# A change to a kernel

A Trainium2 kernel in raw Bass. Each change is traced through the code before it is run; then its result is given, and at the end why.

## The inputs

From the reference program:

~~~python
kernel_name = 'mk_seq_preln_d1_jaxref_r4_6215c9'
~~~

The reference program's inputs, by name, type and shape:

~~~text
L0_attn_x: float32 [8, 1024, 256]
L0_attn_in_proj_w: float32 [1024, 256]
L0_attn_conv_w: float32 [512, 512, 4]
L0_attn_conv_b: float32 [512]
L0_attn_dt_w: float32 [512, 512]
L0_attn_dt_b: float32 [512]
L0_attn_A_log: float32 [512, 16]
L0_attn_D: float32 [512]
L0_attn_B_w: float32 [16, 512]
L0_attn_C_w: float32 [16, 512]
L0_attn_out_w: float32 [256, 512]
L0_ffn_gate_w: float32 [8, 256]
L0_ffn_w_gate: float32 [8, 256, 352]
L0_ffn_w_up: float32 [8, 256, 352]
L0_ffn_w_down: float32 [8, 352, 256]
L0_ffn_sw_gate: float32 [256, 352]
L0_ffn_sw_up: float32 [256, 352]
L0_ffn_sw_down: float32 [352, 256]
L0_ffn_shared_gate_w: float32 [1, 256]
~~~

## The kernel

This version passes the check below. Parts that the changes do not touch are left out, as marked.

~~~python
from contextlib import ExitStack
import concourse.bass as bass
from concourse import mybir
F32 = mybir.dt.float32
F32R = mybir.dt.float32r
I32 = mybir.dt.int32
U32 = mybir.dt.uint32
ALU = mybir.AluOpType
ACT = mybir.ActivationFunctionType
AX = mybir.AxisListType
BATCH, SEQ, DM = 8, 1024, 256
DI, NS, TAPS = 512, 16, 4
EXPERTS, HID = 8, 352
TOK = BATCH * SEQ
P = 128
TC = 256
CHUNKS = TOK // TC
PER_SEQ = SEQ // TC
NT = TC // P
KM = DM // P
KD = DI // P
FFNS = EXPERTS + 1
HB = 3
HROWS = [P, P, HID - 2 * P]
UNITS = HB
PICKS = 2
TILE = TC
CAP = TOK + TILE
TILES = TOK * PICKS // TILE + EXPERTS
XG_ROWS = EXPERTS * CAP + TILE
OUT_ROWS = TOK + TILE
HALO = TAPS - 1
NEAR = 4
PIECES = NS // NEAR
THRING = 2 * HB
VRING = 8
RING = 4
V_BANKS = 3
MUL_LEAD, DECAY_LEAD = 5, 3
PASSES = [(0, 0), (0, 1), (1, 0)]
BY_POOL = [0, 2, 4, 6, 8, 10, 12]
ROW = DM + 4
ID_COL, W_COL = DM, DM + 1
LN_EPS, STATE_EPS, DT_MIN, CLIP = 1e-5, 1e-6, 1e-4, 5.0
CLIP_EXP = 0.006737946999085467
EVACS, PROJ_USES, POST_USES = 4, 8, 6
HEAD = 1
class Chunk:
    def __init__(self, quad, pos):
        self.quad, self.pos = quad, pos
        self.par = pos % 2
        self.pair = quad * 2 + pos // 2
        self.index = quad * 4 + pos
    def plus(self, n):
        k = self.pos + n
        return Chunk(self.quad + k // 4, k % 4)
    def fixed(self):
        return isinstance(self.index, int)
def wait(eng, sem, value):
    if not isinstance(value, int) or value > 0:
        eng.wait_ge(sem, value)
GU_SLOT, GATE_SLOT, GATED_SLOT = [11, 12, 14], [12, 13, 15], [13, 14, 15]
MIX_SLOT = 1
CONV_SLOT, Z_SLOT = [0, 1, 3, 4], [9, 10]
def pool_products(n):
    return sum(1 for m in BY_POOL if m < n)
def dve_products(n):
    return n - pool_products(n)
def units_of(slot, slots):
    return [u for u in range(UNITS) if slots[u] == slot]
def build(nc, x, wx, wconv, wz, wdt, wbc, wout, conv_b, dt_b, d_skip, a_log, wgate, wgu, wd, out):
    x_v = x.rearrange("(c k p) d -> c p k d", p=P, k=NT)
    out_v = out[0:TOK, :].rearrange("(c k p) d -> c p k d", p=P, k=NT)
    xg = nc.dram_tensor("x_by_expert", [XG_ROWS, ROW], F32, kind="Internal").ap()
    b_scratch = nc.dram_tensor("b_scratch", [2, 2 * NS, TC], F32, kind="Internal").ap()
    ctx = ExitStack()
    with ctx:
        def sb(name, shape, dt=F32):
            return ctx.enter_context(nc.sbuf_tensor(name, shape, dt))
        def sem(name):
            return ctx.enter_context(nc.semaphore(name))
# ... lines 82 to 182 left out
        banks = [ctx.enter_context(nc.psum_tensor(f"bank{i}", [P, 512], F32)) for i in range(8)]
        tr_bank, pr_bank, o_bank, v_bank = banks[0:2], banks[2:4], banks[4], banks[5:8]
        def gu_bank(c, u, tiled):
            return v_bank[(c.par + u) % 2] if tiled else pr_bank[1] if u == 1 else o_bank
        def dn_bank(tiled):
            return v_bank[2] if tiled else pr_bank[0]
        def units_out(c, u):
            return c.index * UNITS + u + 1 + 1 + HEAD
# ... lines 191 to 268 left out
        RSTD_STEPS = 4
        NORM_STEPS = NT + NT - 1
        POST_STEPS = 1 + NT + (NT - 1) + (NT - 1) + NT + 2
        EARLY_LOADS, SMALL_LOADS = 7, 4
        def v_slot(c, n, h):
            return v_bank[(halves(c, n) + h) % V_BANKS]
        def halves(c, n):
            return (c.index * NS + n) * 2
        def products(c, n):
            return c.index * len(BY_POOL) + pool_products(n), (c.index * dve_products(NS) + dve_products(n)) * 2
        def kept(c, n):
            before_c = c.quad * 3 + min(c.pos, 3)
            return before_c * len(BY_POOL) + pool_products(n), (before_c * dve_products(NS) + dve_products(n)) * 2
        def before(c, n, h):
            k = halves(c, n) + h - V_BANKS
            return None if k < 0 else (Chunk(0, 0).plus(k // (2 * NS)), k // 2 % NS, k % 2)
        def hid_slot(c, u):
            return (u + c.par * UNITS) % THRING
        def run(body):
# ... lines 288 to 301 left out
            for pos in range(4):
                body.tile(Chunk(0, pos), False)
            for t in range(4, TILES):
                body.tile(c0.plus(t), t == TILES - 1)
        def counted(t):
            return Chunk(t.quad + CHUNKS // 4, t.pos)
        def late_of(post):
            return None if not post or (post.fixed() and post.index == 0) else post.plus(-1)
        LAST = Chunk(0, 0).plus(CHUNKS - 1)
        class Phases:
            def before_tiles(self):
                pass
        block = ctx.enter_context(nc.Block())
        @block.sync
        def _(sp):
            def sp_wait(sem_, value):
                wait(sp, sem_, value)
                sp.sem_inc(sp_settled, 1)
            def load_x(c):
                sp_wait(pr_ready, c.plus(-2).index * PROJ_USES + 1)
                sp.dma_start(x_in[c.par][:, :, :], x_v[c.index, :, :, :]).then_inc(x_loaded[c.par], 16)
            def load_res(c):
                sp_wait(x1_stored[c.par], c.pair * 16 + 16)
                sp.dma_start(x1[c.par][:, :, :], x_v[c.index, :, :, :]).then_inc(res_loaded, 16)
# ... lines 326 to 348 left out
            def store(c):
                sp_wait(mix_done, c.index + 1 + HEAD)
                sp.dma_start(out_v[c.index, :, :, :], x1[c.par][:, :, :]).then_inc(x1_stored[c.par], 16)
            class Body(Phases):
                eng = sp
                def start(self):
# ... lines 355 to 376 left out
                    for p in range(PIECES - 1):
                        load_c(Chunk(0, 0), p)
                def __call__(self, scan, post, proj, norm):
                    if norm:
                        load_x(norm)
                    if scan:
                        load_c(scan, PIECES - 1)
# ... lines 384 to 395 left out
                def before_tiles(self):
                    store(LAST)
                    sp.wait_ge(tab_ready, 1)
                    for e in range(EXPERTS):
                        row = sp.value_load(tab_zero[0:1, e:e + 1], min_val=0, max_val=XG_ROWS - TILE)
                        sp.dma_start(xg_rows(row), zeros[:, :, :]).then_inc(zero_done, 16)
                    sp.wait_ge(zero_done, 16 * EXPERTS)
                    for i in range(2):
                        sp.wait_ge(scat_done[i], CHUNKS // 2 * PICKS * NT * 16 + 16)
                    self.load_tokens(Chunk(0, 0))
                def load_tokens(self, t):
                    row = sp.value_load(tab[0:1, 1, bass.ds(t.index, 1)], min_val=0, max_val=XG_ROWS - TILE)
                    sp_wait(o_ready, POST_USES * CHUNKS + t.index - 1)
                    sp_wait(ids_ready, t.index - 1)
                    sp.dma_start(xt[t.par], xg_rows(row)).then_inc(xt_loaded[t.par], 16)
# ... lines 411 to 420 left out
            def xg_rows(row):
                return xg[bass.ds(row, TILE), :].rearrange("(k p) d -> p k d", p=P)
# ... lines 423 to 426 left out
        def _(pe):
            mm = nc.tensor.matmul
            def transposes(bank, tiles):
                for n, tile in enumerate(tiles):
                    last = nc.tensor.transpose(bank[:, n * P:(n + 1) * P], tile, ident[:, :])
                return last
            def proj_norm(c):
                pe.wait_ge(xn_ready, c.index * NT + NT)
                wait(pe, zs_done, c.index * NT - 1)
                transposes(pr_bank[0], [x_in[c.par][:, k, b * P:(b + 1) * P] for b in range(KM) for k in range(NT)]) \
                    .then_inc(pr_ready, 1)
# ... lines 438 to 477 left out
            def skip(c):
                wait(pe, y_ready, c.index * NT)
                for k in range(NT):
                    for b in range(KD):
                        mm(tr_bank[k][:, b * P:(b + 1) * P], uT[c.par][:, b, k * P:(k + 1) * P], diag_d[:, b, :],
                           start=(b == 0), stop=False, skip_group_check=True)
            def state_transpose(c, n):
                by_pool, by_dve = products(c, n + 1)
                if n in BY_POOL:
                    pe.wait_ge(pool_product, by_pool)
                else:
                    pe.wait_ge(dve_product, by_dve)
                for k in range(NT):
                    for b in range(KD):
                        last = mm(tr_bank[k][:, b * P:(b + 1) * P], v[n % VRING][:, b, k * P:(k + 1) * P], ident[:, :],
                                  is_transpose=True, start=False, stop=(n == NS - 1), skip_group_check=True)
                last.then_inc(tr_ready, 1)
            def post_y(c, h):
                pe.wait_ge(y_ready, c.index * NT + NT)
                wait(pe, o_free, c.index * POST_USES + h + HEAD)
                if h == 0:
                    pe.wait_ge(h_ready, units_out(c.plus(-1), 2))
                transposes(o_bank, [y_tok[:, k, b * P:(b + 1) * P]
                                    for b in (2 * h, 2 * h + 1) for k in range(NT)]).then_inc(o_ready, 1)
# ... lines 502 to 508 left out
            def post_norm(c):
                pe.wait_ge(xn2_ready, c.index * NT + NT)
                pe.wait_ge(o_free, c.index * POST_USES + 3 + HEAD)
                transposes(o_bank, [xn2[c.par][:, k, b * P:(b + 1) * P] for b in range(KM) for k in range(NT)]) \
                    .then_inc(o_ready, 1)
# ... lines 514 to 521 left out
            def post_rank(c):
                pe.wait_ge(hot_ready, c.index + 1)
                pe.wait_ge(o_free, c.index * POST_USES + 5 + HEAD)
                mm(o_bank[:, 0:(NT + 1) * EXPERTS], ones[0:1, :],
                   base[0:1, :].unsqueeze(1).to_broadcast([1, NT + 1, EXPERTS]), start=True, stop=False,
                   skip_group_check=True)
                for n in range(PICKS):
                    mm(o_bank[:, 0:NT * EXPERTS], upper[:, :], hot[:, n, :, :], start=False, stop=False,
                       skip_group_check=True)
                for n in range(PICKS):
                    for b in range(NT):
                        later = NT - b
                        last = mm(o_bank[:, (b + 1) * EXPERTS:(NT + 1) * EXPERTS], ones[:, :],
                                  hot[:, n, b, :].unsqueeze(1).to_broadcast([P, later, EXPERTS]), start=False,
                                  stop=(n == PICKS - 1 and b == NT - 1), skip_group_check=True)
                last.then_inc(o_ready, 1)
            def gate_up(c, u, w, xT, tiled):
                bank = gu_bank(c, u, tiled)
                if tiled:
                    pe.wait_ge(h_ready, c.index * UNITS + u + HEAD)
                elif u == 0:
                    pe.wait_ge(o_free, (c.index + 1) * POST_USES + HEAD)
                elif u == 1:
                    pe.wait_ge(zs_done, (min(c.index + 3, CHUNKS) if c.fixed() else c.index + 3) * NT)
                else:
                    pe.wait_ge(h_ready, units_out(c, 0))
                rows = HROWS[u]
                for g in range(2):
                    col = g * HID + u * P
                    for b in range(KM):
                        last = mm(bank[0:rows, g * TC:(g + 1) * TC], w[:, b, col:col + rows], xT[:, b, :],
                                  start=(b == 0), stop=(b == KM - 1))
                last.then_inc(gu_ready, 1)
            def shared_down(c):
                if c.fixed() and c.index + 4 > CHUNKS:
                    pe.wait_ge(zs_done, CHUNKS * NT)
                else:
                    pe.wait_ge(xn_low, c.index + 4)
                down(c, w_dn, False)
            def down(c, w, tiled):
                pe.wait_ge(h_ready, c.index * UNITS + HB + 1 + HEAD)
                pe.wait_ge(mix_done, c.index + HEAD)
                for k in range(NT):
                    for m in range(HB):
                        rows = HROWS[m]
                        last = mm(dn_bank(tiled)[:, k * DM:(k + 1) * DM],
                                  hid[0:rows, hid_slot(c, m), k * P:(k + 1) * P], w[0:rows, m, :],
                                  start=(m == 0), stop=(m == HB - 1))
                last.then_inc(dn_ready, 1)
            def tile_transpose(t):
                pe.wait_ge(xt_loaded[t.par], t.pair * 16 + 16)
                pe.wait_ge(o_free, CHUNKS * POST_USES + t.index + HEAD)
                transposes(o_bank, [xt[t.par][:, k, b * P:(b + 1) * P] for b in range(KM) for k in range(NT)]) \
                    .then_inc(o_ready, 1)
            def project(c, slot):
                if slot in CONV_SLOT:
                    n = CONV_SLOT.index(slot)
                    proj_conv(c, n // 2, n % 2)
                if slot == 5:
                    proj_bc(c)
                if slot in (6, 7):
                    proj_dt(c, slot - 6)
                if slot in Z_SLOT:
                    proj_z(c, Z_SLOT.index(slot))
            class Body(Phases):
                eng = pe
                def start(self):
                    pe.sem_inc(dn_ready, 1 + HEAD)
                    pe.wait_ge(x_part_loaded, 16)
                    for t in range(TAPS):
                        pe.wait_ge(tap_loaded[t], 16)
                        for b in range(KM):
                            n = t * KM + b
                            if n == TAPS * KM - 1:
                                pe.wait_ge(pool_const, 11)
                                pe.wait_ge(comp_done, 2 + 1)
                                pe.wait_ge(low_done, 2 + 1)
                                proj_norm(Chunk(0, 0))
                            for m in range(KD):
                                last = mm(banks[n][:, :], raw_x[:, m, b * P:(b + 1) * P],
                                          raw_conv[:, m, t, :], start=(m == 0), stop=(m == KD - 1))
                            last.then_inc(comp_mm, 1)
                    pe.wait_ge(comp_done, TAPS * KM)
                    pe.wait_ge(low_done, TAPS * KM)
                    pe.wait_ge(dve_const, 1)
                    pe.wait_ge(w_early, 16 * EARLY_LOADS)
                    for slot in range(NS):
                        project(Chunk(0, 0), slot)
                    proj_norm(Chunk(0, 1))
                def __call__(self, scan, post, proj, norm):
                    for slot in range(NS):
                        if slot == 0 and post:
                            state_transpose(post, NS - 2)
                            state_transpose(post, NS - 1)
                        if slot == 0 and late_of(post):
                            shared_down(late_of(post))
                        if post and slot in (1, 2):
                            post_y(post, slot - 1)
                        if slot == 2 and scan:
                            skip(scan)
                        if slot > 1 and scan:
                            state_transpose(scan, slot - 2)
                        if post and slot == 3:
                            post_out(post)
                        if post and slot == 8:
                            post_route(post)
                        if post and slot == 10:
                            post_rank(post)
                        if proj:
                            project(proj, slot)
                        if post and slot == 6:
                            post_norm(post)
                        if norm and slot == 13:
                            proj_norm(norm)
                        if post:
                            for u in units_of(slot, GU_SLOT):
                                gate_up(post, u, w_gu, xn2T, False)
                def before_tiles(self):
                    shared_down(LAST)
                    tile_transpose(Chunk(0, 0))
                def tile(self, t, last):
                    c = counted(t)
                    pe.wait_ge(o_free, CHUNKS * POST_USES + t.index + 1 + HEAD)
                    pe.wait_ge(gu_loaded[t.par], t.pair * 16 + 16)
                    gate_up(c, 0, t_gu[t.par], xtT[t.par], True)
                    if not last:
                        tile_transpose(t.plus(1))
                    gate_up(c, 1, t_gu[t.par], xtT[t.par], True)
                    if not (t.fixed() and t.index == 0):
                        self.tile_down(t.plus(-1))
                    gate_up(c, 2, t_gu[t.par], xtT[t.par], True)
                    if last:
                        self.tile_down(t)
                def tile_down(self, t):
                    pe.wait_ge(dn_loaded[t.par], t.pair * 16 + 16)
                    down(counted(t), t_dn[t.par], True)
            run(Body())
        @block.scalar
        def _(act):
            af = nc.scalar.activation
            def decays(c, n):
                if n == 0:
                    act.wait_ge(dt_ready, c.index * NT + NT)
                wait(act, half_ready, halves(c, n - RING + 1))
                for b in range(KD):
                    last = af(da[n % RING][:, b, :], dt[c.par][:, b, :], ACT.Exp, scale=neg_a[:, b, n:n + 1])
                last.then_inc(da_ready, 1)
            def bank_free(c, n, h):
                if n in BY_POOL:
                    act.wait_ge(half_ready, halves(c, n) + h + 1)
                elif c.pos != 3:
                    act.wait_ge(dve_kept, kept(c, n)[1] + h + 1)
                else:
                    act.wait_ge(dve_product, products(c, n)[1] + h + 1)
            def add_eps(c, n, h):
                act.wait_ge(v_mul, c.index * NS + n + 1)
                last = before(c, n, h)
                if last:
                    bank_free(*last)
                af(v_slot(c, n, h)[:, :], v[n % VRING][:, 2 * h:2 * h + 2, :].rearrange("p b t -> p (b t)"), ACT.Identity,
                   bias=eps_col[:, 0:1]).then_inc(v_ready, 1)
            def keep_last(c, n):
                act.wait_ge(half_ready, halves(c, n + 1))
                af(carry[:, n, :], v[n % VRING][:, :, TC - 1], ACT.Copy).then_inc(carry_done, 1)
            def normed(dst, src, scale, shift, ready):
                for k in range(NT):
                    af(dst[:, k, 0:DM], src[:, k, :], ACT.Identity, scale=scale[:, k:k + 1],
                       bias=shift[:, k:k + 1]).then_inc(ready, 1)
            def norm_apply(c):
                act.wait_ge(p_rstd_ready, (c.index + 1) * RSTD_STEPS)
                normed(x_in[c.par], x_in[c.par], p_rstd, p_shift, xn_ready)
            def take_normed(c):
                act.wait_ge(pr_ready, c.index * PROJ_USES + 1)
                wait(act, xn_low, c.index)
                for part in xnT:
                    tail = part[:, :, TC:TC + HALO] if c.pos else halo_zero[:, :, :]
                    af(part[:, :, 0:HALO], tail, ACT.Copy).then_inc(halo_done, 1)
                act.wait_ge(halo_done, c.index * 2 + 2)
                af(xnT[0][:, :, HALO:HALO + TC], pr_bank[0][:, :].rearrange("p (b t) -> p b t", b=KM), ACT.Copy) \
                    .then_inc(evac, 1)
            def project(c, slot):
                done = c.index * PROJ_USES
                if slot in (2, 5):
                    h = slot // 3
                    act.wait_ge(pr_ready, done + 2 + h)
                    for j in range(2):
                        b = 2 * h + j
                        last = af(uT[c.par][:, b, :], pr_bank[1 - h][:, j * TC:(j + 1) * TC], ACT.Identity,
                                  bias=vec[:, 0, b:b + 1])
                    last.then_inc(evac, 1)
                if slot in (7, 8):
                    h = slot - 7
                    act.wait_ge(pr_ready, done + 5 + h)
                    for j in range(2):
                        b = 2 * h + j
                        block_ = pr_bank[h][:, j * TC:(j + 1) * TC]
                        last = af(block_, block_, ACT.Tanh, scale=0.5, bias=half_b[:, b:b + 1])
                    last.then_inc(sig_ready, 1)
                if slot == 6:
                    act.wait_ge(pr_ready, done + 4)
                    wait(act, b_written, c.index * 16)
                    af(b_row[:, :], pr_bank[1][0:2 * NS, 0:TC], ACT.Copy).then_inc(evac, 1)
                    act.wait_ge(evac, (c.index + 1) * EVACS)
                    act.sem_inc(b_ready, 1)
                if slot in (10, 11):
                    k = slot - 10
                    act.wait_ge(pr_ready, done + 7 + k)
                    wait(act, y_ready, c.index * NT - NT)
                    af(zs[c.par][:, k, :], pr_bank[k][:, :], ACT.Tanh, scale=0.5).then_inc(zt_ready, 1)
            def finish(c, slot):
                if slot in (1, 2):
                    h = slot - 1
                    act.wait_ge(o_ready, c.index * POST_USES + h + 1)
                    af(yT[:, 2 * h:2 * h + 2, :], o_bank[:, :].rearrange("p (b t) -> p b t", b=2), ACT.Copy) \
                        .then_inc(o_free, 1)
                if slot == 6:
                    act.wait_ge(o_rstd_ready, (c.index + 1) * RSTD_STEPS)
                    act.wait_ge(scat_done[c.par], c.pair * PICKS * NT * 16 + 16)
                    normed(xn2[c.par], x1[c.par], o_rstd, o_shift, xn2_ready)
                if slot == 7:
                    act.wait_ge(o_ready, c.index * POST_USES + 4)
                    af(xn2T[:, :, :], o_bank[:, :].rearrange("p (b t) -> p b t", b=KM), ACT.Copy).then_inc(o_free, 1)
                if slot == 10:
                    act.wait_ge(top_ready, c.index + 1)
                    wait(act, second_done, c.index)
                    for k in range(NT):
                        af(r_exp[:, 0, k:k + 1], top[:, k, 0:1], ACT.Exp, scale=-1.0, bias=top[:, k, 1:2])
                    act.wait_ge(lg_done, c.index + 1)
                    af(r_exp[:, 1, :], lg_shared[:, :], ACT.Exp, scale=-1.0).then_inc(r_exp_ready, 1)
                    act.wait_ge(r_exp_ready, c.index + 1)
                    af(r_den[:, :, :], r_exp[:, :, :], ACT.Identity, scale=2.0, bias=two_col[:, 0:1]) \
                        .then_inc(r_den_ready, 1)
                if slot == 11:
                    wait(act, token_done, c.index)
                    af(xn2[c.par][:, :, ID_COL].bitcast(U32), token_f[:, :], ACT.Copy).then_inc(id_ready, 1)
                    act.wait_ge(id_ready, c.index + 1)
                    af(token_f[:, :], token_f[:, :], ACT.Identity, bias=chunk_col[:, 0:1]).then_inc(token_done, 1)
                if slot == 12:
                    act.wait_ge(dest_f_ready, c.index + 1)
                    af(dest[c.par][:, :], dest_f[:, :], ACT.Copy).then_inc(dest_ready, 1)
            def gate(c, u, tiled):
                rows = HROWS[u]
                bank = gu_bank(c, u, tiled)
                act.wait_ge(gu_ready, c.index * UNITS + u + 1)
                act.wait_ge(dn_ready, c.index + HEAD)
                af(hid[0:rows, hid_slot(c, u), :], bank[0:rows, 0:TC], ACT.Tanh, scale=0.5).then_inc(th_ready, 1)
            class Body(Phases):
                eng = act
                def start(self):
                    act.wait_ge(w_small, 16 * SMALL_LOADS)
                    af(a_exp[:, :, :], a_raw[:, :, :], ACT.Exp).then_inc(a_exp_done, 1)
                    for n in range(TAPS * KM):
                        if n == TAPS:
                            norm_apply(Chunk(0, 0))
                        if n < TAPS * KM - 1:
                            act.wait_ge(comp_mm, n + 1)
                        if n == TAPS * KM - 1:
                            act.wait_ge(pool_const, 11)
                            take_normed(Chunk(0, 0))
                            act.wait_ge(comp_mm, n + 1)
                        af(w_conv[0][:, n // KM, n % KM, :], banks[n][:, :], ACT.Copy).then_inc(comp_done, 1)
                    act.wait_ge(w_early, 16 * EARLY_LOADS)
                    af(w_z[0][:, :, :], raw_z, ACT.Copy).then_inc(comp_done, 1)
                    act.wait_ge(dve_const, 3)
                    norm_apply(Chunk(0, 1))
                    for slot in range(NS):
                        project(Chunk(0, 0), slot)
                        if slot == 8:
                            decays(Chunk(0, 0), 0)
                    add_eps(Chunk(0, 0), 0, 0)
                    add_eps(Chunk(0, 0), 0, 1)
                    decays(Chunk(0, 0), 1)
                    add_eps(Chunk(0, 0), 1, 0)
                    decays(Chunk(0, 0), 2)
                    take_normed(Chunk(0, 1))
                def __call__(self, scan, post, proj, norm):
                    def ahead(n):
                        return (None, 0) if not scan else (scan, n) if n < NS else (proj, n - NS)
                    for slot in range(NS):
                        c, n = ahead(slot + DECAY_LEAD)
                        if c:
                            decays(c, n)
                        c, n = ahead(slot + 1)
                        if c:
                            add_eps(c, n, 1)
                        if norm and slot == 2:
                            norm_apply(norm)
                        if proj:
                            project(proj, slot)
                        if post:
                            finish(post, slot)
                        if post:
                            for u in units_of(slot, GATE_SLOT):
                                gate(post, u, False)
                        if norm and slot == 14:
                            take_normed(norm)
                        if scan and slot in BY_POOL and scan.pos != 3:
                            keep_last(scan, slot)
                        c, n = ahead(slot + 2)
                        if c:
                            add_eps(c, n, 0)
                def before_tiles(self):
                    self.turned(Chunk(0, 0))
                def turned(self, t):
                    act.wait_ge(o_ready, CHUNKS * POST_USES + t.index + 1)
                    af(xtT[t.par], o_bank[:, :].rearrange("p (b t) -> p b t", b=KM), ACT.Copy).then_inc(o_free, 1)
                def tile(self, t, last):
                    c = counted(t)
                    gate(c, 0, True)
                    if not last:
                        self.turned(t.plus(1))
                    gate(c, 1, True)
                    if not (t.fixed() and t.index == 0):
                        self.tile_out(t.plus(-1))
                    gate(c, 2, True)
                    if last:
                        self.tile_out(t)
                def tile_out(self, t):
                    act.wait_ge(dn_ready, counted(t).index + 2 + HEAD)
                    if not (t.fixed() and t.pair == 0):
                        act.wait_ge(sent[t.par], t.pair * NT * 16)
                    act.wait_ge(ids_ready, t.index + 1)
                    for k in range(NT):
                        last = af(yt[t.par][:, k, :], dn_bank(True)[:, k * DM:(k + 1) * DM], ACT.Copy,
                                  scale=wts[t.pos][:, k:k + 1])
                    last.then_inc(yt_ready, 1)
                    act.wait_ge(yt_ready, t.index + 1)
                    act.sem_inc(mix_done, 1)
            run(Body())
        @block.gpsimd
        def _(pool):
            def dt_times_u(c):
                if c.fixed() and c.index == 0:
                    pool.wait_ge(dtu_ready, 1)
                    return
                pool.wait_ge(dt_ready, c.index * 2 + 2)
                wait(pool, v_mul, c.index * NS)
                nc.gpsimd.tensor_tensor(out=dtu[:, :, :], in0=dt[c.par][:, :, :], in1=uT[c.par][:, :, :],
                                        op=ALU.mult).then_inc(dtu_ready, 1)
                pool.wait_ge(dtu_ready, c.index + 1)
            def c_times_state(c, n):
                pool.wait_ge(half_ready, halves(c, n + 1))
                if c.pos != 3:
                    pool.wait_ge(carry_done, kept(c, n + 1)[0])
                pool.wait_ge(c_loaded[n // NEAR], c.index * 16 + 16)
                row = c_all[n // NEAR][:, n % NEAR:n % NEAR + 1, :].to_broadcast([P, KD, TC])
                s = v[n % VRING][:, :, :]
                nc.gpsimd.tensor_tensor(out=s, in0=s, in1=row, op=ALU.mult).then_inc(pool_product, 1)
            def b_times_dtu(c, n):
                piece = n // NEAR
                if n == 0:
                    dt_times_u(c)
                if n % NEAR == 0:
                    pool.wait_ge(b_loaded[piece % 2], (c.index * 2 + piece // 2 + 1) * 16)
                wait(pool, tr_ready, c.index * NS + n - VRING + 1)
                row = b_all[piece % 2][:, n % NEAR:n % NEAR + 1, :].to_broadcast([P, KD, TC])
                nc.gpsimd.tensor_tensor(out=v[n % VRING][:, :, :], in0=dtu[:, :, :], in1=row, op=ALU.mult) \
                    .then_inc(v_mul, 1)
            def rstd(out, var, mv, shift, ready, done, c):
                pool.wait_ge(ready, c.index + 1)
                nc.gpsimd.tensor_tensor(out=var[:, :], in0=mv[:, :, 1], in1=ln_eps[:, :], op=ALU.add) \
                    .then_inc(done, 1)
                pool.wait_ge(done, c.index * RSTD_STEPS + 1)
                nc.gpsimd.tensor_tensor(out=out[:, :], in0=var[:, :], in1=neg_half[:, :], op=ALU.pow) \
                    .then_inc(done, 1)
                pool.wait_ge(done, c.index * RSTD_STEPS + 2)
                nc.gpsimd.tensor_tensor(out=shift[:, :], in0=mv[:, :, 0], in1=out[:, :], op=ALU.mult) \
                    .then_inc(done, 1)
                pool.wait_ge(done, c.index * RSTD_STEPS + 3)
                nc.gpsimd.tensor_tensor(out=shift[:, :], in0=shift[:, :], in1=minus_one[:, :], op=ALU.mult) \
                    .then_inc(done, 1)
            def second_weight(c):
                pool.wait_ge(scat_done[c.par], c.pair * PICKS * NT * 16 + 16 + NT * 16)
                w = xn2[c.par][:, :, W_COL]
                nc.gpsimd.tensor_tensor(out=w, in0=w, in1=r_exp[:, 0, :], op=ALU.mult).then_inc(second_done, 1)
            def scatter(c, n):
                if n == 0:
                    pool.wait_ge(dest_ready, c.index + 1)
                    pool.wait_ge(id_ready, c.index + 1)
                else:
                    pool.wait_ge(second_done, c.index + 1)
                pool.sem_inc(pool_settled, 1)
                for k in range(NT):
                    m = n * NT + k
# ... lines 906 to 908 left out
            class Body(Phases):
                eng = pool
                def start(self):
# ... lines 912 to 948 left out
                    for n in range(MUL_LEAD):
                        b_times_dtu(Chunk(0, 0), n)
                def __call__(self, scan, post, proj, norm):
                    for slot in range(NS):
                        if scan and slot - 1 in BY_POOL:
                            c_times_state(scan, slot - 1)
                        if post and slot == 5:
                            rstd(o_rstd, o_var, o_mv, o_shift, o_var_ready, o_rstd_ready, post)
                        if norm and slot == 1:
                            rstd(p_rstd, p_var, p_mv, p_shift, p_var_ready, p_rstd_ready, norm)
                        if post and slot == 13:
                            scatter(post, 0)
# ... lines 961 to 968 left out
                def before_tiles(self):
                    for i in range(2):
                        pool.wait_ge(x1_stored[i], 16 * (CHUNKS // 2) + 16)
                    pool.wait_ge(dump_zero, 16 * NT)
                def tile(self, t, last):
                    if not (t.fixed() and t.index == 0):
                        self.send(t.plus(-1))
                    if last:
                        self.send(t)
# ... lines 978 to 991 left out
        def _(dve):
            vec_e = nc.vector
            def settle():
                dve.sem_inc(settled, 1)
            class Steps:
                def __init__(self, sem_, per, c):
                    self.sem, self.per, self.c, self.k = sem_, per, c, 0
                def did(self, ins):
                    self.k += 1
                    ins.then_inc(self.sem, 1)
                def sync(self):
                    dve.wait_ge(self.sem, self.c.index * self.per + self.k)
# ... lines 1004 to 1012 left out
            def norm_stats(c):
                dve.wait_ge(x_loaded[c.par], c.pair * 16 + 16)
                wait(dve, xn_ready, c.index * NT)
                stats(c, x_in[c.par], p_st, p_mv, Steps(norm_step, NORM_STEPS, c), p_var_ready, p_rstd_ready)
            def low_normed(c):
                dve.wait_ge(evac, c.index * EVACS + 1)
                vec_e.tensor_tensor(out=xnT[1][:, :, HALO:HALO + TC],
                                    in0=pr_bank[0][:, :].rearrange("p (b t) -> p b t", b=KM),
                                    in1=xnT[0][:, :, HALO:HALO + TC], op=ALU.subtract).then_inc(xn_low, 1)
# ... lines 1022 to 1027 left out
            def proj_gate(c, k):
                dve.wait_ge(zt_ready, c.index * NT + k + 1)
                g = zs[c.par][:, k, :]
                vec_e.scalar_tensor_tensor(out=g, in0=g, scalar=1.0, in1=pr_bank[k][:, :], op0=ALU.add,
                                           op1=ALU.mult).then_inc(zs_done, 1)
            def scans(c, n, flag):
                if n % 2 == 0:
                    with dve.If(flag > 0):
                        dve.wait_ge(da_ready, c.index * NS + n + 2)
                        pair = room[:, VRING + n % RING:VRING + n % RING + 2, :, :]
                        vec_e.tensor_scalar_max(pair, pair, CLIP_EXP).then_inc(clip_done, 1)
                        dve.wait_ge(clip_done, c.index * (NS // 2) + n // 2 + 1)
                        settle()
                dve.wait_ge(da_ready, c.index * NS + n + 1)
                by_pool, by_dve = kept(c.plus(-1), n + 1)
                if c.pos and n in BY_POOL:
                    dve.wait_ge(carry_done, by_pool)
                if c.pos and n not in BY_POOL:
                    dve.wait_ge(dve_kept, by_dve)
                for h in range(2):
                    dve.wait_ge(v_ready, halves(c, n) + h + 1)
                    for j in range(2):
                        b = 2 * h + j
                        init = carry[:, n, b:b + 1] if c.pos else 0.0
                        p = v_slot(c, n, h)[:, j * TC:(j + 1) * TC]
                        s = v[n % VRING][:, b, :] if n in BY_POOL else p
                        last = vec_e.tensor_tensor_scan(s, da[n % RING][:, b, :], p, init, ALU.mult, ALU.add)
                    last.then_inc(half_ready, 1)
            def c_times_state(c, n):
                dve.wait_ge(c_loaded[n // NEAR], c.index * 16 + 16)
                row = c_all[n // NEAR][:, n % NEAR:n % NEAR + 1, :].to_broadcast([P, 2, TC])
                for h in range(2):
                    dve.wait_ge(half_ready, halves(c, n) + h + 1)
                    vec_e.tensor_tensor(out=v[n % VRING][:, 2 * h:2 * h + 2, :],
                                        in0=v_slot(c, n, h)[:, :].rearrange("p (j t) -> p j t", j=2), in1=row,
                                        op=ALU.mult).then_inc(dve_product, 1)
                    last = v_slot(c, n, h)[:, :].rearrange("p (j t) -> p j t", j=2)[:, :, TC - 1]
                    if c.pos != 3:
                        vec_e.tensor_copy(carry[:, n, 2 * h:2 * h + 2], last).then_inc(dve_kept, 1)
# ... lines 1067 to 1073 left out
            def finish(c, slot, step):
                if slot == 0:
                    post_gate(c)
                if slot == 4:
                    dve.wait_ge(o_ready, c.index * POST_USES + 3)
                    dve.wait_ge(res_loaded, c.index * 16 + 16)
                    r = x1[c.par][:, :, :].rearrange("p k d -> p (k d)")
                    step.did(vec_e.tensor_tensor(out=r, in0=o_bank[:, :], in1=r, op=ALU.add))
                    step.sync()
                    dve.sem_inc(o_free, 1)
                    stats(c, x1[c.par], o_st, o_mv, step, o_var_ready, o_rstd_ready)
                if slot == 9:
                    dve.wait_ge(o_ready, c.index * POST_USES + 5)
                    settle()
                    lg = o_bank[:, 0:NT * FFNS].rearrange("p (k e) -> p k e", k=NT)
                    for k in range(NT - 1):
                        step.did(vec_e.max(top[:, k, :], lg[:, k, 0:EXPERTS]))
                    vec_e.max(top[:, NT - 1, :], lg[:, NT - 1, 0:EXPERTS]).then_inc(top_ready, 1)
                    wait(dve, r_exp_ready, c.index)
                    vec_e.tensor_copy(lg_shared[:, :], lg[:, :, EXPERTS]).then_inc(lg_done, 1)
                    dve.wait_ge(top_ready, c.index + 1)
                    settle()
                    for k in range(NT):
                        step.did(vec_e.max_index(top_i[:, k, :], top[:, k, :], lg[:, k, 0:EXPERTS]))
                    step.sync()
                    full = [P, PICKS, NT, EXPERTS]
                    vec_e.tensor_tensor(
                        out=hot[:, :, :, :],
                        in0=o_bank[:, NT * FFNS:NT * FFNS + EXPERTS].unsqueeze(1).unsqueeze(1).to_broadcast(full),
                        in1=top_i[:, :, 0:PICKS].rearrange("p k n -> p n k").unsqueeze(3).to_broadcast(full),
                        op=ALU.is_equal).then_inc(hot_ready, 1)
                    dve.wait_ge(hot_ready, c.index + 1)
                    dve.sem_inc(o_free, 1)
                if slot == 11:
                    dve.wait_ge(r_den_ready, c.index + 1)
                    step.did(vec_e.reciprocal(w_sh[c.par][:, :], r_den[:, 1, :]))
                    vec_e.reciprocal(xn2[c.par][:, :, W_COL], r_den[:, 0, :])
                    dve.wait_ge(o_ready, c.index * POST_USES + 6)
                    for n in range(PICKS):
                        last = vec_e.tensor_tensor(
                            out=picked[:, n, :, :],
                            in0=o_bank[:, 0:NT * EXPERTS].rearrange("p (k e) -> p k e", k=NT), in1=hot[:, n, :, :],
                            op=ALU.mult)
                    step.did(last)
                    vec_e.tensor_copy(base[:, :], o_bank[:, NT * EXPERTS:(NT + 1) * EXPERTS]).then_inc(o_free, 1)
                    step.sync()
                    vec_e.tensor_reduce(dest_f[:, :], picked[:, :, :, :].rearrange("p n k e -> p (n k) e"), AX.X,
                                        ALU.add).then_inc(dest_f_ready, 1)
                    assert step.k == POST_STEPS, step.k
            def gated(c, u, tiled):
                rows = HROWS[u]
                dve.wait_ge(th_ready, c.index * UNITS + u + 1)
                h = hid[0:rows, hid_slot(c, u), :]
                vec_e.scalar_tensor_tensor(out=h, in0=h, scalar=1.0, in1=gu_bank(c, u, tiled)[0:rows, 0:TC],
                                           op0=ALU.add, op1=ALU.mult).then_inc(hg_ready, 1)
                dve.wait_ge(hg_ready, c.index * UNITS + u + 1)
                vec_e.tensor_tensor(out=h, in0=h, in1=gu_bank(c, u, tiled)[0:rows, TC:2 * TC], op=ALU.mult) \
                    .then_inc(h_ready, 1)
            def mix(c):
                dve.wait_ge(dn_ready, c.index + 2 + HEAD)
                for k in range(NT):
                    r = x1[c.par][:, k, :]
                    last = vec_e.scalar_tensor_tensor(out=r, in0=dn_bank(False)[:, k * DM:(k + 1) * DM],
                                                      scalar=w_sh[c.par][:, k:k + 1], in1=r, op0=ALU.mult,
                                                      op1=ALU.add)
                last.then_inc(mix_done, 1)
            def tile_table():
                done = [0]
                def did(ins):
                    done[0] += 1
                    ins.then_inc(table_step, 1)
                    dve.wait_ge(table_step, done[0])
                full = [P, TILES, EXPERTS]
                did(vec_e.tensor_copy(tab_zero[:, :], base[:, :]))
                did(vec_e.tensor_tensor(out=n_tok[:, :], in0=base[:, :], in1=first_row[:, :], op=ALU.subtract))
                did(vec_e.tensor_scalar_mul(t_row[:, :], step_f[:, :], float(TILE)))
                did(vec_e.tensor_tensor(
                    out=n_gt[:, :, :], in0=n_tok[:, :].unsqueeze(2).to_broadcast([P, EXPERTS, TOK // TILE]),
                    in1=t_row[:, 0:TOK // TILE].unsqueeze(1).to_broadcast([P, EXPERTS, TOK // TILE]), op=ALU.is_gt))
                did(vec_e.tensor_reduce(n_tiles[:, :], n_gt[:, :, :], AX.X, ALU.add))
                did(vec_e.tensor_tensor_scan(n_incl[:, :], ones[:, 0:EXPERTS], n_tiles[:, :], 0.0, ALU.mult, ALU.add))
                did(vec_e.tensor_tensor(out=past[:, :, :], in0=n_incl[:, :].unsqueeze(1).to_broadcast(full),
                                        in1=step_f[:, :].unsqueeze(2).to_broadcast(full), op=ALU.is_le))
                did(vec_e.tensor_reduce(t_exp[:, :], past[:, :, :], AX.X, ALU.add))
                did(vec_e.tensor_tensor(out=past_t[:, :, :], in0=past[:, :, :],
                                        in1=n_tiles[:, :].unsqueeze(1).to_broadcast(full), op=ALU.mult))
                did(vec_e.tensor_reduce(t_used[:, :], past_t[:, :, :], AX.X, ALU.add))
                did(vec_e.tensor_tensor(out=t_row[:, :], in0=step_f[:, :], in1=t_used[:, :], op=ALU.subtract))
                did(vec_e.tensor_scalar_mul(t_row[:, :], t_row[:, :], float(TILE)))
                did(vec_e.tensor_scalar_mul(t_used[:, :], t_exp[:, :], float(CAP)))
                did(vec_e.tensor_tensor(out=t_row[:, :], in0=t_row[:, :], in1=t_used[:, :], op=ALU.add))
                did(vec_e.tensor_copy(tab[:, 0, :], t_exp[:, :]))
                did(vec_e.tensor_scalar_min(t_row[:, :], t_row[:, :], float(EXPERTS * CAP)))
                vec_e.tensor_copy(tab[:, 1, :], t_row[:, :]).then_inc(tab_ready, 1)
            class Body(Phases):
                eng = dve
                def start(self):
                    dve.sem_inc(h_ready, 1 + HEAD)
                    dve.sem_inc(o_free, HEAD)
                    dve.sem_inc(mix_done, HEAD)
                    dve.wait_ge(w_small, 16 * SMALL_LOADS)
                    dve.wait_ge(pool_const, 11)
                    for b in range(KD):
                        last = vec_e.tensor_scalar(out=diag_d[:, b, :], in0=ident[:, :], scalar1=vec[:, 2, b:b + 1],
                                                   scalar2=None, op0=ALU.mult)
                    last.then_inc(dve_const, 1)
                    vec_e.tensor_copy(step_f[:, :], step_i[:, :])
                    vec_e.tensor_copy(token_f[:, :], token_i[:, :])
                    vec_e.tensor_copy(iota_f[:, :], iota_i[:, :]).then_inc(dve_const, 1)
                    dve.wait_ge(dve_const, 2)
                    vec_e.tensor_scalar_mul(first_row[:, :], iota_f[:, :], float(CAP))
                    vec_e.tensor_scalar_mul(base[:, :], iota_f[:, :], float(CAP))
                    dve.wait_ge(a_exp_done, 1)
                    vec_e.tensor_scalar_mul(half_b[:, :], vec[:, 1, :], 0.5)
                    vec_e.tensor_scalar_mul(neg_a[:, :, :], a_exp[:, :, :], -0.5).then_inc(dve_const, 1)
                    vec_e.reduce_max(a_max[:, 0:1], a_exp[:, :, :].rearrange("p b n -> p (b n)"), AX.X) \
                        .then_inc(dve_const, 1)
                    norm_stats(Chunk(0, 0))
                    for n in range(TAPS * KM):
                        if n == TAPS * KM - 1:
                            low_normed(Chunk(0, 0))
                            dve.wait_ge(w_early, 16 * EARLY_LOADS)
                            vec_e.tensor_scalar_mul(w_bc[:, :, 0:NS], w_bc[:, :, 0:NS], 0.5)
                        dve.wait_ge(comp_done, n + 1)
                        vec_e.tensor_tensor(out=w_conv[1][:, n // KM, n % KM, :], in0=banks[n][:, :],
                                            in1=w_conv[0][:, n // KM, n % KM, :], op=ALU.subtract) \
                            .then_inc(low_done, 1)
                    dve.wait_ge(comp_done, TAPS * KM + 1)
                    vec_e.tensor_tensor(out=w_z[1][:, :, :], in0=raw_z, in1=w_z[0][:, :, :], op=ALU.subtract) \
                        .then_inc(low_done, 1)
                    norm_stats(Chunk(0, 1))
                    dve.wait_ge(a_max_done, 1)
                    vec_e.tensor_scalar(out=a_flag[:, :], in0=a_max[:, 1:2], scalar1=CLIP, scalar2=None,
                                        op0=ALU.is_gt).then_inc(dve_const, 1)
                    dve.wait_ge(dve_const, 5)
                    self.flag = dve.value_load(a_flag[0:1, 0:1], min_val=0, max_val=1)
                    dve.wait_ge(evac, 3)
                    for h in range(2):
                        proj_dt(Chunk(0, 0), h)
                        dve.wait_ge(dt_ready, h + 1)
                        last = vec_e.tensor_tensor(out=dtu[:, 2 * h:2 * h + 2, :], in0=dt[0][:, 2 * h:2 * h + 2, :],
                                                   in1=uT[0][:, 2 * h:2 * h + 2, :], op=ALU.mult)
                    last.then_inc(dtu_ready, 1)
                    proj_gate(Chunk(0, 0), 0)
                    proj_gate(Chunk(0, 0), 1)
                    low_normed(Chunk(0, 1))
                def __call__(self, scan, post, proj, norm):
                    step = Steps(post_step, POST_STEPS, post) if post else None
                    for slot in range(NS):
                        if scan:
                            scans(scan, slot, self.flag)
                        if scan and slot not in BY_POOL:
                            c_times_state(scan, slot)
                        if post:
                            finish(post, slot, step)
                        if proj and slot in (8, 9):
                            proj_dt(proj, slot - 8)
                        if proj and slot == 11:
                            proj_gate(proj, 0)
                            proj_gate(proj, 1)
                        if norm and slot == 15:
                            low_normed(norm)
                        if norm and slot == 0:
                            norm_stats(norm)
                        if post:
                            for u in units_of(slot, GATED_SLOT):
                                gated(post, u, False)
                            if slot == MIX_SLOT and late_of(post):
                                mix(late_of(post))
                def before_tiles(self):
                    mix(LAST)
                    tile_table()
                def tile(self, t, last):
                    gated(counted(t), 0, True)
                    gated(counted(t), 1, True)
                    dve.wait_ge(xt_loaded[t.par], t.pair * 16 + 16)
                    if not (t.fixed() and t.quad == 0):
                        dve.wait_ge(sent[t.par], (t.pair - 1) * NT * 16)
                    vec_e.tensor_copy(ids[t.pos][:, :], xt[t.par][:, :, ID_COL].bitcast(U32))
                    vec_e.tensor_copy(wts[t.pos][:, :], xt[t.par][:, :, W_COL]).then_inc(ids_ready, 1)
                    gated(counted(t), 2, True)
            assert PER_SEQ == 4
            run(Body())
def kernel(**inputs):
    import numpy as np
    import concourse.bacc as bacc
    from concourse import mybir as _mybir
    from concourse.bass_utils import run_bass_kernel_spmd
    g = {k: np.asarray(v) for k, v in inputs.items()}
    cont = np.ascontiguousarray
    def rows(a):
        return cont(a.reshape(-1, P, a.shape[1]).transpose(1, 0, 2))
    def cols(a):
        return cont(np.moveaxis(a.reshape(-1, P, *a.shape[1:]), 0, 1))
    in_w = g["L0_attn_in_proj_w"]
    gu = np.concatenate([np.concatenate([g["L0_ffn_w_gate"], g["L0_ffn_w_up"]], axis=2),
                         np.concatenate([g["L0_ffn_sw_gate"], g["L0_ffn_sw_up"]], axis=1)[None]], axis=0)
    dn = np.concatenate([g["L0_ffn_w_down"], g["L0_ffn_sw_down"][None]], axis=0)
    dn = np.concatenate([dn, np.zeros((FFNS, HB * P - HID, DM), dn.dtype)], axis=1)
    arrays = {
        "x": cont(g["L0_attn_x"].reshape(TOK, DM)),
        "wx": rows(in_w[0:DI]),
        "wconv": cont(g["L0_attn_conv_w"].transpose(1, 2, 0).reshape(KD, P, TAPS, DI).transpose(1, 0, 2, 3)),
        "wz": rows(in_w[DI:2 * DI].T),
        "wdt": rows(g["L0_attn_dt_w"].T),
        "wbc": rows(np.concatenate([g["L0_attn_B_w"], g["L0_attn_C_w"]], axis=0).T),
        "wout": rows(g["L0_attn_out_w"].T),
        "conv_b": cols(g["L0_attn_conv_b"]),
        "dt_b": cols(g["L0_attn_dt_b"]),
        "d_skip": cols(g["L0_attn_D"]),
        "a_log": cols(g["L0_attn_A_log"]),
        "wgate": rows(np.concatenate([g["L0_ffn_gate_w"], g["L0_ffn_shared_gate_w"]], axis=0).T),
        "wgu": cont(gu.reshape(FFNS, KM, P, 2 * HID).transpose(0, 2, 1, 3)),
        "wd": cont(dn.reshape(FFNS, HB, P, DM).transpose(0, 2, 1, 3)),
    }
    nc = bacc.Bacc("TRN2", target_bir_lowering=False, num_devices=1)
    args = [nc.dram_tensor(f"in_{k}", a.shape, _mybir.dt.from_np(a.dtype), kind="ExternalInput").ap()
            for k, a in arrays.items()]
    out = nc.dram_tensor("out_0", (OUT_ROWS, DM), F32, kind="ExternalOutput").ap()
    build(nc, *args, out)
    r = run_bass_kernel_spmd(nc, [{f"in_{k}": a for k, a in arrays.items()}], core_ids=[0])
    return r.results[0]["out_0"][:TOK].reshape(BATCH, SEQ, DM)
~~~

## The check

Each version is built for the chip and then run in the instruction-level simulator with its race detector on. The run must end, and the outputs must be finite and agree with the reference within bounds. A version can fail by a data race, a semaphore race, a deadlock, NaN or inf, wrong values, a read of memory that it has not written, or a refusal by the build. The simulator fills memory that was never written with NaN and refuses most reads of bytes that still belong to an earlier tile.

## Change 1, to the kernel above

~~~diff
--- before.py
+++ after.py
@@ -612,9 +612,10 @@
                     for slot in range(NS):
                         if slot == 0 and post:
                             state_transpose(post, NS - 2)
-                            state_transpose(post, NS - 1)
                         if slot == 0 and late_of(post):
                             shared_down(late_of(post))
+                        if slot == 0 and post:
+                            state_transpose(post, NS - 1)
                         if post and slot in (1, 2):
                             post_y(post, slot - 1)
                         if slot == 2 and scan:
@@ -1222,6 +1223,11 @@
                     for slot in range(NS):
                         if scan:
                             scans(scan, slot, self.flag)
+                        if norm and slot == 15:
+                            low_normed(norm)
+                        if post and slot == 15:
+                            for u in units_of(slot, GATED_SLOT):
+                                gated(post, u, False)
                         if scan and slot not in BY_POOL:
                             c_times_state(scan, slot)
                         if post:
@@ -1231,13 +1237,12 @@
                         if proj and slot == 11:
                             proj_gate(proj, 0)
                             proj_gate(proj, 1)
-                        if norm and slot == 15:
-                            low_normed(norm)
                         if norm and slot == 0:
                             norm_stats(norm)
                         if post:
                             for u in units_of(slot, GATED_SLOT):
-                                gated(post, u, False)
+                                if slot != 15:
+                                    gated(post, u, False)
                             if slot == MIX_SLOT and late_of(post):
                                 mix(late_of(post))
                 def before_tiles(self):
~~~

### Trace

1. The hunks, in the diff's order.
- PE, first part: `state_transpose(post, NS - 1)` leaves its place directly after state 14.
- PE, second part: it returns after `shared_down(late_of(post))`. Touched: `tr_bank`, `v[7]`, `tr_ready`, `dve_product`; `shared_down` touches `pr_bank[0]`, `hid`, `xn_low`, `h_ready`, `mix_done`, `dn_ready`.
- DVE, first hunk: in slot 15, `low_normed(norm)` and `gated(post, 2, False)` (`GATED_SLOT` is `[13, 14, 15]`) are issued between `scans` and `c_times_state`. Touched: `xnT[1]`, `pr_bank[0]`, `o_bank`, `hid`, `evac`, `xn_low`, `th_ready`, `hg_ready`, `h_ready`.
- DVE, second hunk: the old slot-15 copies of both calls are removed. No shape, operand or space changes.

2. Chunk numbering. `run` is left out. The `start` bodies project chunk 0 and norm chunk 1, so a call with scan s has post s-1, proj s+1, norm s+2. `late_of(post)` is s-2. Increment counts per call are unchanged on both engines. `finish`, `proj_dt` and `proj_gate` do nothing in slot 15. The new DVE order there is scans(15), `low_normed`, `gated`, `c_times_state(15)`.

3. Can PE's `shared_down` in call s wait on something behind state 15's transpose? With c = s-2 it waits as follows.
- `xn_low >= s+2`. `start` gives 2, for chunks 0 and 1, so chunk j brings the count to j+1. s+2 comes from `low_normed(s+1)` in DVE call s-1, slot 15. For s=2 the value 4 comes from chunk 3, in call 1.
- `h_ready >= 3c+5`. The count starts at 2, so this is unit 2 of chunk c, gated in call s-1, slot 15.
- `mix_done >= c+1`. This is `mix(s-3)`, call s-1, slot 1.
All three come from the previous DVE call. Their own inputs are `evac` from `take_normed` (ACT slot 14, after PE `proj_norm` in slot 13), `th_ready` from `gate` (ACT slot 15, after `gate_up` in PE slot 14) and, for `mix(s-3)`, `dn_ready` from `shared_down(s-3)` (PE slot 0). These PE steps belong to call s-1 and precede the moved transpose. For the last chunks the wait is `zs_done >= CHUNKS * NT`, raised in slot 11 of an earlier call.

4. Does ACT reach slot-15 `gate` before DVE does `c_times_state(15)`? In ACT slot 15 the order is `decays(proj, 2)`, `add_eps(proj, 0, 1)`, `gate`, `add_eps(proj, 1, 0)`. With s=0 the values are these.
- `decays` waits `half_ready >= halves(c, -1)` = 30, met after scan 14.
- `add_eps(1, 0, 1)`: k = 33-3 = 30, which is state 15, h 0, of chunk 0. State 15 is not in `BY_POOL`, so `bank_free` waits `dve_kept >= kept(c, 15)[1] + 0 + 1`. `dve_products(15)` = 15-7 = 8, so the value is 17 for chunk 0.
The 17th `dve_kept` increment is the `tensor_copy(carry...)` of state 15, h 0, inside DVE's `c_times_state(scan, 15)`. For pos 3 the wait is on `dve_product`, raised in the same function. So ACT's slot-15 `gate(post, 2)` is issued only after DVE has done the first half of `c_times_state(scan, 15)`.

5. The new DVE side. `gated(post, 2)` begins with `dve.wait_ge(th_ready, c.index * UNITS + u + 1)`, and it now stands before `c_times_state(scan, 15)`. `th_ready` is raised only by ACT's `gate`. In call s=0 post is absent, so `gated` is skipped. `low_normed(2)` waits `evac >= 9`, from ACT slot 14. The adds ahead of it there need state 14 h 0 (`add_eps(scan, 15, 1)`, k = 31-3 = 28), already done by DVE slot 14. Call 0 proceeds.

6. Call s=1, post chunk 0, slot 15.
- DVE waits `th_ready >= 3`. Units 0 and 1 gave 2 in ACT slots 12 and 13.
- ACT stands in `add_eps(chunk 2, 0, 1)`: k = 64+1-3 = 62, chunk `62 // 32` = 1, n = 31 % 16 = 15, h = 0. `kept(chunk 1, 15)[1]` = (1·9 + 8)·2 = 34, so it waits `dve_kept >= 35`.
- DVE has given 18 for chunk 0 and 16 for states 1, 3, 5, 7, 9, 11, 13, 14 of chunk 1, a total of 34. The 35th is behind the `th_ready` wait.
- ACT's third `gate` is behind the `dve_kept` wait.
Each wait holds its own engine's later instructions, and neither semaphore has another printed source. The cycle is closed on every schedule. Should `before` be evaluated at the first fixed quad or symbolically inside `run`, the dependency on state 15 is the same.

7. Remaining places. `down` overwrites `pr_bank[0]` only after `xn_low`, which `low_normed` raises on completion of its read, so that order holds. Delaying state 15's transpose delays `tr_ready`, whose count still rises in state order. Pool's `wait(pool, tr_ready, ...)` guards reuse of `v[7]` unchanged. No race arises before call 1, slot 15.

8. Weighing. The PE reorder is safe by step 3. The DVE move of `gated(post, 2)` ahead of `c_times_state(scan, 15)` forms a two-engine cycle with ACT, through `th_ready` and `dve_kept`, certain at the first call with a post chunk. The forecast is a deadlock.

Verdict before the run: it deadlocks (chance of passing: 2 in 100).

### Result

The version deadlocked.

~~~text
DeadlockException: Deadlock detected!
simulate(): machine quiescent with 8 timeline(s) still parked — deadlock:
  Core 0: ACT waits for DVE, DVE waits for ACT.
  The program has branches, so an instruction said to be still to come may never run.
  Core 0: ACT is stuck at I-20246 (Activation, kernel.py:682): dve_kept (Sem126) is 34 and must be >= 35. DVE I-33728 (TensorCopy, kernel.py:1067) would add 1, but comes 4 instructions after I-33722, where DVE is stuck; 397 more instructions would add to it.
  Core 0: DVE is stuck at I-33722 (TensorScalarPtr, kernel.py:1128): th_ready (Sem184) is 2 and must be >= 3. ACT I-20249 (Activation, kernel.py:768) would add 1, but comes 2 instructions after I-20246, where ACT is stuck; 309 more instructions would add to it.
  Core 0: PL is stuck at I-29318 (EventSemaphore, just before kernel.py:870): half_ready (Sem145) is 64 and must be >= 66. DVE I-33744 (TensorScalarPtr, kernel.py:1055) would add 1, but comes 13 instructions after I-33722, where DVE is stuck; 959 more instructions would add to it.
  Core 0: SP is stuck at I-244 (EventSemaphore, just before kernel.py:348): dve_product (Sem125) is 34 and must be >= 36. DVE I-33727 (TensorTensor, kernel.py:1062) would add 1, but comes 3 instructions after I-33722, where DVE is stuck; 541 more instructions would add to it.
  Core 0: PE is stuck at I-6281 (EventSemaphore, just before kernel.py:567): h_ready (Sem186) is 4 and must be >= 5. DVE I-33724 (TensorTensor, kernel.py:1131) would add 1, but comes 
~~~

## Trying a fix

Step 6 found this cycle: ACT's `add_eps` waits with `dve_kept` 34 of 35, DVE's moved `gated` with `th_ready` 2 of 3. ACT must raise `th_ready` before the slot-15 `add_eps`; moving its `gate` keeps the change's DVE order.

~~~diff
--- before.py
+++ after.py
@@ -803,4 +803,7 @@
                         if c:
                             decays(c, n)
+                        if post and slot == 15:
+                            for u in units_of(slot, GATE_SLOT):
+                                gate(post, u, False)
                         c, n = ahead(slot + 1)
                         if c:
@@ -814,5 +817,6 @@
                         if post:
                             for u in units_of(slot, GATE_SLOT):
-                                gate(post, u, False)
+                                if slot != 15:
+                                    gate(post, u, False)
                         if norm and slot == 14:
                             take_normed(norm)
~~~

ACT's third `gate` now follows `decays(proj, 2)`, which needs scan 14, and `gu_ready` from PE slot 14, which needs state 12. Neither needs `c_times_state(15)`, so `th_ready` reaches 3 and DVE then raises `dve_kept`. Counts are unchanged, and `hid` keeps its `dn_ready` guard. The remaining risk is an ordering in left-out lines that rested on the old slot-15 sequence; it looks small. Chance of passing: 88 in 100.

The patched version passed the check.

The pass confirms that the cycle through `th_ready` and `dve_kept` is gone, though the patched version was not run on a chip. The patch cures the fault and keeps both reorders of the change. It adds one order on ACT: in slot 15 `add_eps(proj, 0, 1)` now stands behind `gate`'s waits for `gu_ready` and `dn_ready`. Putting only `gated` back behind `c_times_state` is another place to mend, untested.

## Why change 1 failed

The rule comes from the code and the Trainium skill, "PSUM — Partial Sum Buffer": ScalarE and VectorE queues are strict FIFO, so a blocked wait holds every increment behind it. Before the change, `c_times_state` for state 15 ran ahead of `gated`, which let ACT pass `add_eps`.

A chip would hang too (not run): the Trainium skill, "Debugging Trainium Hangs", names unsatisfiable semaphore waits as a cause of hangs.

The trace in hindsight. Steps 4 to 6 decided it, and the counts of step 6 (`dve_kept` 34 of 35, `th_ready` 2 of 3) are those of the message.

Step 2 inferred the chunk numbering from the `start` bodies because `run` is left out, and the last sentence of step 6 guessed at how `run` evaluates `before`. The printed counts bear out the numbering for this call, and `half_ready` at 64 shows two chunks scanned.

Step 3's `h_ready >= 3c+5` gives 5 for c = 0, matching PE's stall at 4, likely in `down`. The patched version keeps the PE reorder and passes, which agrees with steps 3 and 7 as far as the simulator goes.

To carry over. When a call that contains a wait moves earlier on one engine's queue, list the increments it now stands ahead of. Then check whether the engine it waits on needs one of those increments, directly or through another engine, before it reaches the awaited instruction.
